# A change to a kernel

A Trainium2 kernel in raw Bass. Each change is traced through the code before it is run; then its result is given, and at the end why.

## The inputs

The reference program's inputs, by name, type and shape:

~~~text
L0_attn_x: float32 [32, 256, 128]
L0_attn_Wq: float32 [128, 128]
L0_attn_bq: float32 [128]
L0_attn_Wk: float32 [128, 128]
L0_attn_bk: float32 [128]
L0_attn_Wv: float32 [128, 128]
L0_attn_bv: float32 [128]
L0_attn_Wo: float32 [128, 128]
L0_attn_bo: float32 [128]
L0_ffn_gate_w: float32 [8, 128]
L0_ffn_gate_b: float32 [8]
L0_ffn_w1: float32 [8, 512, 128]
L0_ffn_b1: float32 [8, 512]
L0_ffn_w2: float32 [8, 128, 512]
L0_ffn_b2: float32 [8, 128]
L1_attn_W_qkv: float32 [128, 384]
L1_attn_b_qkv: float32 [384]
L1_attn_ln_w: float32 [128]
L1_attn_ln_b: float32 [128]
L1_ffn_shared_w1: float32 [512, 128]
L1_ffn_shared_w2: float32 [128, 512]
L1_ffn_experts_w1: float32 [8, 512, 128]
L1_ffn_experts_w2: float32 [8, 128, 512]
L1_ffn_gate_w: float32 [8, 128]
~~~

## The kernel

This version passes the check below. Parts that the changes do not touch are left out, as marked.

~~~python
import concourse.bass as bass
from concourse import mybir
from contextlib import ExitStack
F32 = mybir.dt.float32
BF16 = mybir.dt.bfloat16
U32 = mybir.dt.uint32
I32 = mybir.dt.int32
ALU = mybir.AluOpType
ACT = mybir.ActivationFunctionType
AX = mybir.AxisListType
P = 128
B, S, D = 32, 256, 128
T = B * S
TT = 512
# ... lines 15 to 20 left out
HID = 512
HC = HID // P
# ... lines 23 to 33 left out
RND = 8
NB0 = -(-(NS + E - 1) // RND) * RND
NB1 = -(-(TOPK * NS + E - 1) // RND) * RND
# ... lines 37 to 48 left out
def beyond(t, ahead, n):
    return isinstance(t, int) and t + ahead >= n
def started(t, k):
    return not isinstance(t, int) or t >= k
# ... lines 53 to 63 left out
        ins = dve.bn_stats(st[:, j, :], rows[:, j, :])
# ... lines 65 to 68 left out
        ins = dve.bn_aggr(mv[:, j, :], st[:, j, :])
    return ins
def inverse_deviation(pool, mv, rstd, eps, mhalf, added, count):
    pool.tensor_tensor(rstd, mv[:, :, 1], eps[:], ALU.add).then_inc(added, 1)
    pool.wait_ge(added, count + 1)
    return pool.tensor_tensor(rstd, rstd, mhalf[:], ALU.pow)
def layer_kernel(nc, x, Wq, bq, Wk, bk, Wv, bv, Wo, bo, gate0_w, gate0_b, w1_0, b1_0, w2_0, b2_0,
# ... lines 76 to 90 left out
    with ctx:
        def sb(name, shape, dt=F32, c=ctx):
            return c.enter_context(nc.sbuf_tensor(name, shape, dt))
        def pb(name, shape, c, dt=F32):
            return c.enter_context(nc.psum_tensor(name, shape, dt))
        def sem(name):
            return ctx.enter_context(nc.semaphore(name))
        settled = sem("settled")
        ident = sb("ident", [P, P])
# ... lines 100 to 121 left out
        eb0 = sb("eb0", [P, NB0 + RND], I32)
        eb1 = sb("eb1", [P, NB1 + RND], I32)
# ... lines 124 to 129 left out
        def routing_tiles(pre, stack, top):
            r = Routing()
            r.lg = sb(pre + "_lg", [P, SUB, E], F32, stack)
            r.oh = [sb(f"{pre}_oh{i}", [P, SUB, E], F32, stack) for i in range(top)]
            r.hit = sb(pre + "_hit", [P, SUB, E], F32, stack) if top > 1 else r.oh[0]
            r.lg2 = sb(pre + "_lg2", [P, SUB, E], F32, stack) if top > 1 else None
            r.m = [sb(f"{pre}_m{i}", [P, SUB], F32, stack) for i in range(top)]
            r.c = [sb(f"{pre}_c{i}", [P, SUB], F32, stack) for i in range(top)]
            r.rowf = sb(pre + "_rowf", [P, SUB], F32, stack)
            r.rk = sb(pre + "_rk", [P, SUB, E], F32, stack)
            r.pick = sb(pre + "_pick", [P, SUB, E], F32, stack)
            return r
        def first_of_largest(dve, link, lg, oh, m, c, n):
            link(dve.tensor_reduce(m, lg[:], AX.X, ALU.max))
            link(dve.tensor_tensor(oh[:], lg[:], m.unsqueeze(2).broadcast_to([P, n, E]), ALU.is_equal))
            link(dve.tensor_tensor(oh[:], oh[:], prio[:].unsqueeze(1).broadcast_to([P, n, E]), ALU.mult))
            link(dve.tensor_reduce(c[:], oh[:], AX.X, ALU.max))
            link(dve.tensor_tensor(oh[:], oh[:], c[:].unsqueeze(2).broadcast_to([P, n, E]), ALU.is_equal))
# ... lines 148 to 154 left out
        def assign_rows(dve, link, rt, pG, free, rows):
            for j in range(SUB):
                link(dve.tensor_copy(rt.rk[:, j, :], free[:]))
                link(dve.tensor_tensor(free[:], free[:], pG[:, 1, 0, j * E:(j + 1) * E], ALU.add))
            link(dve.tensor_tensor(rt.rk[:], rt.rk[:], pG[:, 0, 0, :].rearrange("p (n e) -> p n e", e=E), ALU.add))
            for oh, row in zip(rt.oh, rows):
                link(dve.tensor_tensor(rt.pick[:], oh[:], rt.rk[:], ALU.mult))
                link(dve.tensor_reduce(rt.rowf[:], rt.pick[:], AX.X, ALU.add))
                link(dve.tensor_copy(row, rt.rowf[:]))
        LINKS0 = 5 + 2 * SUB + 1 + 3
        with ExitStack() as ph:
# ... lines 166 to 177 left out
            pX = pb("pX", [P, TT], ph)
            pQ = pb("pQ", [P, TT], ph)
            pK = pb("pK", [P, TT], ph)
            pV = pb("pV", [P, SUB, D], ph)
            pL = pb("pL", [P, SUB, E], ph)
            pW = pb("pW", [P, 4, P], ph)
            pG = pb("pG", [P, 2, 2, SUB * E], ph)
# ... lines 185 to 212 left out
            def _(sp):
# ... lines 214 to 221 left out
                def store_norm(t, s):
                    sp.dma_start(xn0_d[:, bass.ds(t * SUB, SUB), :], xn[:, s, :, :]).then_inc(a_xnd[s], 16)
                def body(t, q):
# ... lines 225 to 227 left out
                    sp.dma_start(xt[:, q, :, :], x_v[:, bass.ds(t * SUB, SUB), :]).then_inc(a_x[q], 16)
# ... lines 229 to 235 left out
            def _(pool):
                pool.memset(ones[:], 1.0).then_inc(a_const, 1)
                pool.memset(ident[:], 0.0).then_inc(a_const, 1)
# ... lines 239 to 244 left out
                for m in (ident, identb):
# ... lines 246 to 277 left out
                def body(t, s):
                    third_part(t, s, 0)
                    third_part(t, s, 1)
                    if not beyond(t, 3, NT):
# ... lines 282 to 286 left out
            def _(dve):
# ... lines 288 to 299 left out
                def norm(t, q):
# ... lines 301 to 305 left out
                    dve.tensor_copy(xn[:, s, :, D:DR].bitcast(U32),
                                    dest0[:, bass.ds(t * SUB, SUB)].unsqueeze(2))
# ... lines 308 to 311 left out
                def body(t, q):
# ... lines 313 to 317 left out
                    if not beyond(t, 2, NT):
                        norm(t + 2, (q + 2) % 4)
                    dve.wait_ge(a_v, t + 1)
                    dve.tensor_tensor(V[:, bass.ds(t * SUB, SUB), :], pV[:],
                                      bv_bc[:].unsqueeze(1).broadcast_to([P, SUB, D]), ALU.add)
                    dve.tensor_tensor(rt.lg[:], pL[:],
                                      gb_bc[:].unsqueeze(1).broadcast_to([P, SUB, E]), ALU.add)\
# ... lines 325 to 331 left out
                    if not beyond(t, 3, NT):
                        statistics(t + 3, (q + 3) % 4)
                def assign(t):
                    dve.wait_ge(a_cnt, t + 1)
                    assign_rows(dve, chain(dve, a_route, LINKS0 * t + 5), rt, pG, rows0,
                                [row0[:, bass.ds(t * SUB, SUB)]])
# ... lines 338 to 346 left out
            def _(pe):
                pe.wait_ge(a_w, 16 * WLOADS)
                pe.wait_ge(a_const, 7 + E)
                for n in range(4):
                    ins = nc.tensor.transpose(pW[:, n, :], wload[:, n, :], ident[:])
                ins.then_inc(a_wT, 1)
                for n in range(2):
                    ins = nc.tensor.transpose(pG[:, 0, n, 0:E], gload[:, n, :], ident[0:E, 0:E])
                ins.then_inc(a_wT, 1)
                pe.wait_ge(a_wTs, 3)
                def transpose(t, s):
                    pe.wait_ge(a_xn, t + 1)
                    if started(t, 1):
                        pe.wait_ge(a_xT, t)
                    for j in range(SUB):
                        ins = nc.tensor.transpose(pX[:, j * P:(j + 1) * P], xn[:, s, j, 0:D], ident[:])
                    ins.then_inc(a_tr, 1)
# ... lines 364 to 385 left out
            def _(act):
                def copy_x(t, s):
                    act.wait_ge(a_tr, t + 1)
                    if started(t, 2):
                        act.wait_ge(a_v, t - 1)
                    act.copy(xnT[:, s, :], pX[:]).then_inc(a_xT, 1)
                act.wait_ge(a_w, 16 * WLOADS)
                def body(t, s):
                    if not is_last(t, NT):
                        copy_x(t + 1, 1 - s)
# ... lines 396 to 400 left out
                    for n, (ps, bias) in enumerate(((pQ, bqc), (pK, bkc))):
                        act.wait_ge(a_q, 2 * t + n + 1)
                        act.activation(qf[:, n, :], ps[:], ACT.Identity, bias=bias[:]).then_inc(a_qf, 1)
                        act.activation(parts[:, s, n, 0, :], ps[:], ACT.Identity, bias=bias[:])\
# ... lines 405 to 407 left out
                def store(t, s):
                    for n, dst in enumerate((qs_d, ks_d)):
                        act.wait_ge(a_low, 2 * t + n + 1)
                        act.wait_ge(a_mid, 2 * t + n + 1)
                        act.dma_start(dst[:, :, bass.ds(t * TT, TT)].rearrange("a d t -> d a t"),
                                      parts[:, s, n, :, :]).then_inc(a_pd[s], 16)
                copy_x(0, 0)
# ... lines 415 to 425 left out
        def blocks(pre, calls, free, start, xs, eb, bs, nb, ph):
            fill = sb(pre + "fill", [P, E + SPARE, DR], F32, ph)
            cnt = sb(pre + "cnt", [P, E], F32, ph)
            need = sb(pre + "need", [P, E, NS * TOPK], F32, ph)
            nblk = sb(pre + "nblk", [P, E], F32, ph)
            end = [sb(f"{pre}end{i}", [P, E], F32, ph) for i in range(2)]
            past = sb(pre + "past", [P, nb, E], F32, ph)
            mine = sb(pre + "mine", [P, nb, E], F32, ph)
            first = sb(pre + "first", [P, nb, E], F32, ph)
            ebf = sb(pre + "ebf", [P, nb], F32, ph)
            bsf = sb(pre + "bsf", [P, nb], F32, ph)
            lanes = sb(pre + "lanes", [P, 1], F32, ph)
            padf = sb(pre + "padf", [P, E], F32, ph)
            pad = sb(pre + "pad", [P, E], U32, ph)
            def pad_steps(pool):
# ... lines 441 to 449 left out
                for e in range(E):
                    pool.indirect_dma_start(
                        out=xs, out_offset=bass.IndirectOffsetOnAxis(pad[:, e:e + 1], 0),
                        in_=fill[:, e, :], in_offset=None).then_inc(r_dma, 16)
                pool.wait_ge(r_dma, 16 * (E + 1) * (calls + 1))
            def table_steps(dve):
                link = chain(dve, r_link, calls * BLOCK_LINKS)
                dve.wait_ge(r_lane, calls + 1)
                link(dve.tensor_scalar(padf[:], free[:], lanes[:], None, ALU.add))
                dve.tensor_copy(pad[:], padf[:]).then_inc(r_pad, 1)
                link(dve.tensor_tensor(cnt[:], free[:], region[:], ALU.subtract))
                link(dve.tensor_tensor(need[:], cnt[:].unsqueeze(2).broadcast_to([P, E, NS * TOPK]),
                                       thr[:], ALU.is_gt))
                link(dve.tensor_reduce(nblk[:], need[:], AX.X, ALU.add))
                link(dve.tensor_copy(end[0][:], nblk[:]))
                cur, step = 0, 1
                while step < E:
                    a, b = end[cur], end[1 - cur]
                    dve.tensor_copy(b[:, 0:step], a[:, 0:step])
                    link(dve.tensor_tensor(b[:, step:], a[:, step:], a[:, 0:E - step], ALU.add))
                    cur, step = 1 - cur, 2 * step
                last = end[cur]
                link(dve.tensor_tensor(past[:], blk[:, 0:nb, :],
                                       last[:].unsqueeze(1).broadcast_to([P, nb, E]), ALU.is_ge))
                link(dve.tensor_reduce(ebf[:], past[:], AX.X, ALU.add))
                dve.memset(eb[:, nb:], 0)
                link(dve.tensor_scalar(eb[:, 0:nb], ebf[:], float(E - 1), None, ALU.min))
                dve.tensor_scalar(mine[:, :, 0:1], past[:, :, 0:1], -1.0, 1.0, ALU.mult, ALU.add)
                link(dve.tensor_tensor(mine[:, :, 1:E], past[:, :, 0:E - 1], past[:, :, 1:E], ALU.subtract))
                link(dve.tensor_tensor(nblk[:], last[:], nblk[:], ALU.subtract))
                link(dve.tensor_tensor(first[:], blk[:, 0:nb, :],
                                       nblk[:].unsqueeze(1).broadcast_to([P, nb, E]), ALU.subtract))
                link(dve.tensor_scalar(first[:], first[:], float(P), None, ALU.mult))
                link(dve.tensor_tensor(first[:], first[:], region[:].unsqueeze(1).broadcast_to([P, nb, E]),
                                       ALU.add))
                link(dve.tensor_tensor(first[:], first[:], mine[:], ALU.mult))
                link(dve.tensor_reduce(bsf[:], first[:], AX.X, ALU.add))
                link(dve.tensor_tensor(ebf[:], blk[:, 0:nb, 0], last[:, E - 1:E].broadcast_to([P, nb]),
                                       ALU.subtract))
                link(dve.tensor_scalar(ebf[:], ebf[:], float(P), float(E * REG), ALU.mult, ALU.add))
                link(dve.tensor_tensor(ebf[:], ebf[:], past[:, :, E - 1], ALU.mult))
                link(dve.tensor_tensor(bs[:], bsf[:], ebf[:], ALU.add))
            return pad_steps, table_steps
        with ExitStack() as ph:
# ... lines 494 to 504 left out
            R = sb("R", [P, 2, P], F32, ph)
# ... lines 506 to 508 left out
            pA = pb("pA", [P, 2, BG, P], ph)
            pB = pb("pB", [P, 2, 2, BG, P], ph)
            pO = pb("pO", [P, NBG, P], ph)
# ... lines 512 to 536 left out
            def _(sp):
                def load(h, s):
                    for i in range(NPART):
                        for j in range(NPART):
                            r = (NPART * i + j) * DK
                            sp.dma_start(qk[r:r + DK, s, 0, :], qs_d[i, bass.ds(h * DK, DK), :])\
                              .then_inc(b_qk[s], 16)
                    for i in range(NPART):
                        r = NPART * i * DK
                        sp.dma_start(qk[r:r + NPART * DK, s, 1, :],
                                     ks_d[:, bass.ds(h * DK, DK), :]).then_inc(b_qk[s], 16)
                def store(h, w, qh):
                    sp.wait_ge(b_oev, w + 1)
                    settle(sp, settled)
                    for c in range(BG):
                        sp.dma_start(oT_v[bass.ds(h, 1), :, :, c, qh, :].squeeze(0),
                                     Oev[32 * c:32 * c + DK, qh, :, :]).then_inc(b_od[qh], 16)
                def body(h, s):
# ... lines 555 to 557 left out
                    sp.dma_start(xr[:, s, :, :], xn0_d[:, bass.ds(h * SUB, SUB), :]).then_inc(b_xr[s], 16)
# ... lines 559 to 571 left out
            def _(pe):
# ... lines 573 to 582 left out
                def s2_group(n, u, s, j, g):
# ... lines 584 to 586 left out
                    for k in range(2):
                        for i, m in enumerate((mh, ml)):
                            nc.tensor.matmul(pB[:, g % 2, k, :, :], identb[:],
                                             m[:, j % 2, :].unsqueeze(1).broadcast_to([P, BG, P]),
# ... lines 591 to 646 left out
            def _(dve):
# ... lines 648 to 662 left out
                def part_sum(rows, g):
                    dve.tensor_reduce(Zg[:, :, g], rows.rearrange("p b q -> p q b"),
                                      AX.X, ALU.add).then_inc(b_part, 1)
# ... lines 666 to 674 left out
                def unit_sum(u, j):
# ... lines 676 to 678 left out
                    dve.tensor_reduce(Z[:], Zg[:], AX.X, ALU.add).then_inc(b_sum, 1)
# ... lines 680 to 683 left out
                def body(h, s):
                    if started(h, 2):
                        dve.wait_ge(b_sc[s], 32 * (h - s))
                    dve.tensor_copy(idx[:, s, :], row0[:, bass.ds(h * SUB, SUB)]).then_inc(b_idx, 1)
# ... lines 688 to 712 left out
            def _(act):
                def evac(h, qh):
# ... lines 715 to 718 left out
                    act.copy(Oev[:, qh, :, :], pO[:]).then_inc(b_oev, 1)
                def body(h, s):
                    if started(h, 2):
                        act.wait_ge(b_pv, 4 * (h - 1))
                    act.copy(Vh[:, s, :, :], V[:, :, bass.ds(h * DK, DK)]).then_inc(b_vh, 1)
# ... lines 724 to 739 left out
            def _(pool):
                def add_pairs(u, j):
# ... lines 742 to 744 left out
                    pool.tensor_tensor(pairs[:], Ex[:, j, 0:PAIRS, :], Ex[:, j, PAIRS:2 * PAIRS, :],
                                       ALU.add).then_inc(b_pair, 1)
                def body(h, s):
                    for j in range(4):
# ... lines 749 to 752 left out
                        pool.tensor_tensor(Ex[:, j, :, :], Ex[:, j, :, :],
                                           R[:, j % 2, :].unsqueeze(1).broadcast_to([P, B, P]),
# ... lines 755 to 759 left out
                        pool.indirect_dma_start(
                            out=xs0_d, out_offset=bass.IndirectOffsetOnAxis(idx[:, s, j:j + 1], 0),
# ... lines 762 to 767 left out
        w1T = sb("w1T", [P, 2 * E + 1, HID])
        w2T = sb("w2T", [P, 2 * E + 1, HC, D])
        b1c = sb("b1c", [P, E * HC])
# ... lines 771 to 778 left out
        with ExitStack() as ph:
            bo_bc = sb("bo_bc", [P, D], F32, ph)
            w1l = sb("w1l", [P, 4, HC, D], F32, ph)
            w2l = sb("w2l", [P, 4, HID], F32, ph)
            p1 = pb("p1", [P, 2, HID], ph)
            p2 = pb("p2", [P, 2, HC, D], ph)
            b1l = sb("b1l", [E * HC, P], F32, ph)
            pB1 = pb("pB1", [P, E * HC], ph)
            c_w = [sem(f"c_w{i}") for i in range(4)]
            c_b1 = sem("c_b1")
            c_b1T = sem("c_b1T")
            c_s = sem("c_s")
            c_tr = sem("c_tr")
            c_ev1 = sem("c_ev1")
            c_ev2 = sem("c_ev2")
            c_m = sem("c_m")
            SMALL = 8
            block = ph.enter_context(nc.Block())
            pad_steps, table_steps = blocks("r0", 0, rows0, T, xs0_d, eb0, bs0, NB0, ph)
            def groups(eng, one):
                for e in range(E):
                    one(e, e % 4, w1_0, w2_0, e)
                with eng.Fori(0, E // 4) as i:
                    for j in range(4):
                        one(E + 4 * i + j, j, w1_1, w2_1, 4 * i + j)
                one(2 * E, 0, None, None, 0)
            @block.sync
            def _(sp):
                sp.dma_start(b1l[:], b1_0.rearrange("e (c p) -> (e c) p", p=P)).then_inc(c_b1, 16)
                def one(k, s, w1, w2, e):
                    if started(k, 4):
                        sp.wait_ge(c_tr, k - 3)
                    a = sh_w1 if w1 is None else w1[e, :, :]
                    b = sh_w2 if w2 is None else w2[e, :, :]
                    sp.dma_start(w1l[:, s, :, :], a.rearrange("(c p) d -> p c d", p=P)).then_inc(c_w[s], 16)
                    sp.dma_start(w2l[:, s, :], b).then_inc(c_w[s], 16)
                groups(sp, one)
            @block.tensor
            def _(pe):
                def one(k, s, w1, w2, e):
                    pe.wait_ge(c_w[s], 8 * (k - s) + 32)
                    if started(k, 2):
                        pe.wait_ge(c_ev1, k - 1)
                        pe.wait_ge(c_ev2, k - 1)
                    for c in range(HC):
                        nc.tensor.transpose(p1[:, s % 2, c * P:(c + 1) * P], w1l[:, s, c, :], ident[:])
                        ins = nc.tensor.transpose(p2[:, s % 2, c, :], w2l[:, s, c * P:(c + 1) * P], ident[:])
                    ins.then_inc(c_tr, 1)
                groups(pe, one)
                pe.wait_ge(c_b1, 16)
                nc.tensor.transpose(pB1[:], b1l[:], ident[0:E * HC, 0:E * HC]).then_inc(c_b1T, 1)
            @block.scalar
            def _(act):
                act.dma_start(b2x[:], b2_0.partition_broadcast(P)).then_inc(c_s, 16)
                act.dma_start(bo_bc[:], bo.partition_broadcast(P)).then_inc(c_s, 16)
                act.dma_start(wqkv[:], W_qkv).then_inc(c_s, 16)
                act.dma_start(bqk1[:, 0:1], b_qkv[0:D].rearrange("(p a) -> p a", a=1)).then_inc(c_s, 16)
                act.dma_start(bqk1[:, 1:2], b_qkv[D:2 * D].rearrange("(p a) -> p a", a=1)).then_inc(c_s, 16)
                act.dma_start(bv1[:], b_qkv[2 * D:3 * D].partition_broadcast(P)).then_inc(c_s, 16)
                act.dma_start(lnw[:], ln_w.partition_broadcast(P)).then_inc(c_s, 16)
                act.dma_start(lnb[:], ln_b.partition_broadcast(P)).then_inc(c_s, 16)
                def one(k, s, w1, w2, e):
                    act.wait_ge(c_tr, k + 1)
                    act.copy(w1T[:, bass.ds(k, 1), :], p1[:, s % 2, :].unsqueeze(1)).then_inc(c_ev1, 1)
                groups(act, one)
                act.wait_ge(c_b1T, 1)
                act.copy(b1c[:], pB1[:])
            @block.vector
            def _(dve):
                table_steps(dve)
                def one(k, s, w1, w2, e):
                    dve.wait_ge(c_tr, k + 1)
                    dve.tensor_copy(w2T[:, bass.ds(k, 1), :, :], p2[:, s % 2, :, :].unsqueeze(1)).then_inc(c_ev2, 1)
                groups(dve, one)
                dve.wait_ge(c_s, 16 * SMALL)
                dve.tensor_tensor(b2x[:], b2x[:], bo_bc[:].unsqueeze(1).broadcast_to([P, E, D]), ALU.add)
            @block.gpsimd
            def _(pool):
                pad_steps(pool)
                link = chain(pool, c_m, 0)
                link(pool.memset(mdiag[:], 1.0))
                link(pool.memset(mcross[:], 1.0))
                link(pool.affine_select(out=mdiag[:], in_=mdiag[:], compare_op=ALU.is_ge, fill=0.0, base=0,
                                        pattern=[[1, P]], channel_multiplier=-1))
                link(pool.affine_select(out=mdiag[:], in_=mdiag[:], compare_op=ALU.is_ge, fill=0.0,
                                        base=SPAN - 1, pattern=[[-1, P]], channel_multiplier=1))
                link(pool.affine_select(out=mcross[:], in_=mcross[:], compare_op=ALU.is_ge, fill=0.0,
                                        base=SPAN - 1 - P, pattern=[[-1, P]], channel_multiplier=1))
        e_x = [sem(f"e_x{i}") for i in range(RND)]
# ... lines 868 to 876 stand in the diff
        def experts(pre, layer, xs, y, eb, bs, nb, k0):
# ... lines 878 to 889 stand in the diff
                block = ph.enter_context(nc.Block())
                loads = [0]
                def experts_of(eng, k):
                    loads[0] += 1
                    regs = [eng.alloc_register(f"{pre}e{loads[0]}_{j}") for j in range(RND + 2)]
                    eng.load(regs, eb[0:1, bass.ds(k, RND + 2)])
                    return [eng.snap(reg, donate=True, min_val=0, max_val=E - 1) for reg in regs]
                @block.sync
                def _(sp):
                    def body(k, q):
                        first = sp.value_load(bs[0:1, bass.ds(k, 1)], min_val=0, max_val=E * REG + (SPARE - 1) * P)
                        if started(k, RND):
                            sp.wait_ge(e_st[q], 16 // RND * (k0 + k - q))
                            settle(sp, settled)
                        sp.dma_start(xb[:, q, :], xs[bass.ds(first, P), :]).then_inc(e_x[q], 16)
                    sweep(sp, nb, body, RND)
                @block.gpsimd
                def _(pool):
                    def body(k, q):
                        pool.wait_ge(e_yb, k0 + k + 1)
                        settle(pool, settled)
                        pool.indirect_dma_start(
                            out=y, out_offset=bass.IndirectOffsetOnAxis(xb[:, q, D:DR].bitcast(U32), 0),
                            in_=yb[:, q, :], in_offset=None).then_inc(e_st[q], 16)
                    sweep(pool, nb, body, RND)
                    for q in range(RND):
                        pool.wait_ge(e_st[q], 16 // RND * (k0 + nb))
                @block.tensor
                def _(pe):
                    def transpose_x(k, q):
                        pe.wait_ge(e_x[q], 16 // RND * (k0 + k - q) + 16)
# ... lines 921 to 942 stand in the diff
                            ins = nc.tensor.matmul(pY[q % 2][:].unsqueeze(1), hT[:, q % 2, c, :],
                                                   w2L[:, bass.ds(e, 1), c, :],
                                                   start=(c == 0), stop=(c == HC - 1))
                        ins.then_inc(e_y, 1)
                    def body(k, q):
# ... lines 948 to 966 stand in the diff
                    def copy_x(k, q):
                        act.wait_ge(e_xp, k0 + k + 1)
# ... lines 969 to 1007 stand in the diff
                            dve.wait_ge(e_st[q], 16 // RND * (k0 + k - q))
                        if layer == 0:
                            ins = dve.tensor_tensor(yb[:, q, :].unsqueeze(1), pY[q % 2][:].unsqueeze(1),
                                                    b2x[:, bass.ds(e, 1), :], ALU.add)
                        else:
# ... lines 1013 to 1025 stand in the diff
            rt = routing_tiles("d", ph, TOPK)
            idx = sb("d_idx", [P, 4, TOPK, SUB], U32, ph)
            oT = sb("d_oT", [P, 2, TT], F32, ph)
            ye = sb("d_ye", [P, 2, SUB, D], F32, ph)
            acc = sb("d_acc", [P, 4, SUB, D], F32, ph)
            xn = sb("d_xn", [P, 4, TOPK, SUB, DR], F32, ph)
            xnT = sb("d_xnT", [P, 2, TT], F32, ph)
            st = sb("d_st", [P, SUB, 6], F32, ph)
            mv = sb("d_mv", [P, SUB, 2], F32, ph)
            rs = sb("d_rs", [P, SUB], F32, ph)
            st2 = sb("d_st2", [P, SUB, 6], F32, ph)
            mv2 = sb("d_mv2", [P, SUB, 2], F32, ph)
            rs2 = sb("d_rs2", [P, SUB], F32, ph)
            qkT = sb("d_qkT", [P, 2, TT], F32, ph)
            v = sb("d_v", [P, SUB, D], F32, ph)
            sm = sb("d_sm", [P, 2, 3, P], F32, ph)
            o = sb("d_o", [P, SUB, D], F32, ph)
            hT = sb("d_hT", [P, HC, TT], F32, ph)
            pC = pb("d_pC", [P, SUB, D], ph)
            pL = pb("d_pL", [P, SUB, E], ph)
            pH = pb("d_pH", [P, 2, TT], ph)
            pM = pb("d_pM", [P, 2, TT], ph)
            pG = pM[:, 1, 3 * P:4 * P].rearrange("p (a b n) -> p a b n", a=2, b=2)
            pV = pb("d_pV", [P, SUB, D], ph)
            pY = pb("d_pY", [P, SUB, D], ph)
            d_x = [sem(f"d_x{i}") for i in range(4)]
            d_agg = sem("d_agg")
            d_agg2 = sem("d_agg2")
            d_st2 = sem("d_st2s")
            d_copy = sem("d_copy")
            d_hit = sem("d_hit")
            d_cnt = sem("d_cnt")
            d_route = sem("d_route")
            d_sc = [sem(f"d_sc{i}") for i in range(4)]
            d_wo = sem("d_wo")
            d_sum = sem("d_sum")
            d_x1 = sem("d_x1s")
            d_st = sem("d_sts")
            d_ve = sem("d_ve")
            d_rs = sem("d_rss")
            d_xn = sem("d_xns")
            d_tr = sem("d_tr")
            d_xT = sem("d_xTs")
            d_lg = sem("d_lg")
            d_lgs = sem("d_lgs")
            d_up = sem("d_up")
            d_h = sem("d_h")
            d_y = sem("d_y")
            d_qk = sem("d_qk")
            d_qks = sem("d_qks")
            d_v = sem("d_vp")
            d_vs = sem("d_vs")
            d_s = sem("d_s")
            d_sm = sem("d_sms")
            d_o = sem("d_op")
            d_os = sem("d_os")
            d_ve2 = sem("d_ve2")
            d_rs2 = sem("d_rs2s")
            d_ln = sem("d_ln")
            d_ys = sem("d_ys")
            d_acc = sem("d_accs")
            d_x2 = [sem(f"d_x2{i}") for i in range(4)]
            WS = 2 * E
            LINKS = 3
            LINKS1 = 2 * 5 + 3 + 2 * SUB + 1 + 3 * TOPK
            block = ph.enter_context(nc.Block())
            @block.sync
            def _(sp):
                def store(t, q):
                    sp.wait_ge(d_acc, t + 1)
                    settle(sp, settled)
                    sp.dma_start(x2_d[:, bass.ds(t * SUB, SUB), :], acc[:, q, :, :]).then_inc(d_x2[q], 16)
                def body(t, q):
                    if started(t, 4):
                        sp.wait_ge(d_x2[q], 4 * (t - q))
                        settle(sp, settled)
                    if started(t, 2):
                        sp.wait_ge(d_wo, t - 1)
                        settle(sp, settled)
                        sp.wait_ge(d_sum, t - 1)
                        settle(sp, settled)
                    sp.dma_start(oT[:, q % 2, :], oT_d[:, bass.ds(t * TT, TT)]).then_inc(d_x[q], 16)
                    sp.dma_start(ye[:, q % 2, :, :], y0_v[:, bass.ds(t * SUB, SUB), :]).then_inc(d_x[q], 16)
                    sp.dma_start(acc[:, q, :, :], x_v[:, bass.ds(t * SUB, SUB), :]).then_inc(d_x[q], 16)
# ... lines 1110 to 1117 left out
            def _(pe):
# ... lines 1119 to 1127 left out
                def transpose(t, q):
                    pe.wait_ge(d_xn, t + 1)
                    for j in range(SUB):
                        ins = nc.tensor.transpose(pC[:, j, :], xn[:, q, 0, j, 0:D], ident[:])
                    ins.then_inc(d_tr, 1)
# ... lines 1133 to 1140 left out
                def up(t, s, c):
                    if c >= 2:
                        pe.wait_ge(d_h, HC * t + c - 1)
                    elif started(t, 1):
                        pe.wait_ge(d_h, HC * t)
                    nc.tensor.matmul(pH[:, c % 2, :], w1T[:, WS, c * P:(c + 1) * P], xnT[:, s, :],
                                     start=True, stop=True).then_inc(d_up, 1)
                def body(t, q):
# ... lines 1149 to 1151 left out
                    up(t, s, 0)
                    up(t, s, 1)
# ... lines 1154 to 1159 left out
                    up(t, s, 2)
                    up(t, s, 3)
# ... lines 1162 to 1175 left out
                    pe.wait_ge(d_h, HC * (t + 1))
                    if started(t, 1):
                        pe.wait_ge(d_ys, t)
                    for j in range(SUB):
                        for c in range(HC):
                            ins = nc.tensor.matmul(pY[:, j, :], hT[:, c, j * P:(j + 1) * P],
                                                   w2T[:, WS, c, :], start=(c == 0), stop=(c == HC - 1))
# ... lines 1183 to 1202 left out
            def _(act):
                def copy_xT(t, q):
# ... lines 1205 to 1209 left out
                    act.copy(xnT[:, s, :], pC[:].rearrange("p j n -> p (j n)")).then_inc(d_xT, 1)
                    act.copy(xn[:, q, 1, :, 0:D], xn[:, q, 0, :, 0:D]).then_inc(d_copy, 1)
                def silu(t, c):
                    if started(t, 1) and c == 0:
                        act.wait_ge(d_y, t)
                    act.wait_ge(d_up, HC * t + c + 1)
                    act.activation(hT[:, c, :], pH[:, c % 2, :], ACT.Silu).then_inc(d_h, 1)
                def body(t, q):
# ... lines 1218 to 1221 left out
                    for i in range(2):
                        act.wait_ge(d_qk, 2 * t + i + 1)
                        act.activation(qkT[:, i, :], pM[:, i, :], ACT.Identity,
                                       bias=bqk1[:, i:i + 1]).then_inc(d_qks, 1)
# ... lines 1226 to 1232 left out
            def _(dve):
                def first_sum(t, q):
                    s = q % 2
                    dve.wait_ge(d_x[q], 12 * (t - q) + 48)
                    dve.tensor_tensor(acc[:, q, :, :], acc[:, q, :, :], ye[:, s, :, :], ALU.add).then_inc(d_sum, 1)
                    dve.wait_ge(d_wo, t + 1)
                    dve.wait_ge(d_sum, t + 1)
                    dve.tensor_tensor(acc[:, q, :, :], pC[:], acc[:, q, :, :], ALU.add).then_inc(d_x1, 1)
                    dve.wait_ge(d_x1, t + 1)
                    row_statistics(dve, st[:], mv[:], acc[:, q, :, :], d_st, t, settled).then_inc(d_agg, 1)
                def norm(t, q):
# ... lines 1244 to 1246 left out
                    for i in range(TOPK):
                        dve.tensor_copy(xn[:, q, i, :, D:DR].bitcast(U32),
                                        dest1[:, i, bass.ds(t * SUB, SUB)].unsqueeze(2))
# ... lines 1250 to 1253 left out
                def choose(t):
# ... lines 1255 to 1260 left out
                    link(dve.tensor_tensor(rt.lg2[:], rt.lg2[:], rt.lg[:], ALU.add))
                    first_of_largest(dve, link, rt.lg2, rt.oh[1], rt.m[1][:], rt.c[1], SUB)
                    link(dve.tensor_tensor(rt.hit[:], rt.oh[0][:], rt.oh[1][:], ALU.add))
                    dve.sem_inc(d_hit, 1)
                    for i in range(TOPK):
                        dve.tensor_copy(top1[:, i, bass.ds(t * SUB, SUB)], rt.m[i][:])
# ... lines 1267 to 1270 left out
                def finish(t, q):
# ... lines 1272 to 1277 left out
                    link(dve.tensor_tensor(o[:], o[:], lnw[:].unsqueeze(1).broadcast_to([P, SUB, D]), ALU.mult))
                    link(dve.tensor_tensor(o[:], o[:], lnb[:].unsqueeze(1).broadcast_to([P, SUB, D]), ALU.add))
                    dve.wait_ge(d_ys, t + 1)
                    dve.tensor_tensor(acc[:, q, :, :], acc[:, q, :, :], o[:], ALU.add).then_inc(d_acc, 1)
                def body(t, q):
# ... lines 1283 to 1291 left out
                    dve.tensor_tensor(v[:], pV[:], bv1[:].unsqueeze(1).broadcast_to([P, SUB, D]),
                                      ALU.add).then_inc(d_vs, 1)
                    for b in range(2):
                        dve.wait_ge(d_s, 2 * t + b + 1)
                        sc = pM[:, b, :].rearrange("p (n q) -> p n q", q=P)
                        dve.scalar_tensor_tensor(
                            sm[:, b, 0:2, :], sc[:, 0:2, :], SCALE1,
                            mdiag[:].unsqueeze(1).broadcast_to([P, 2, P]),
# ... lines 1300 to 1305 left out
                    dve.tensor_tensor(acc[:, q, :, :], pY[:], acc[:, q, :, :], ALU.add).then_inc(d_ys, 1)
# ... lines 1307 to 1318 left out
            def _(pool):
# ... lines 1320 to 1322 left out
                def scatter(t, q):
# ... lines 1324 to 1326 left out
                    for i in range(TOPK):
                        for j in range(SUB):
                            pool.indirect_dma_start(
                                out=xs1_d, out_offset=bass.IndirectOffsetOnAxis(idx[:, q, i, j:j + 1], 0),
# ... lines 1331 to 1353 left out
        with ExitStack() as ph:
# ... lines 1355 to 1368 left out
            def _(sp):
                def body(t, s):
# ... lines 1371 to 1373 left out
                    sp.dma_start(acc[:, s, :, :], x2_d[:, bass.ds(t * SUB, SUB), :]).then_inc(f_x[s], 16)
                    sp.dma_start(ye[:, s, :, :, :], y1_v[:, bass.ds(t * SUB, SUB), :, :]).then_inc(f_x[s], 16)
                sweep(sp, NT, body, 4)
            @block.vector
            def _(dve):
                def gates_of(t, s):
                    if started(t, 4):
                        dve.wait_ge(f_2, t - 3)
                    for i in range(TOPK):
                        ins = dve.tensor_copy(gt[:, s, i, :], gate[:, i, bass.ds(t * SUB, SUB)])
                    ins.then_inc(f_i, 1)
                def body(t, s):
                    dve.wait_ge(f_i, t + 1)
                    dve.wait_ge(f_x[s], 8 * (t - s) + 32)
                    for i, done in enumerate((f_1, f_2)):
                        for j in range(SUB):
                            ins = dve.scalar_tensor_tensor(acc[:, s, j, :], ye[:, s, j, i, :],
                                                           gt[:, s, i, j:j + 1], acc[:, s, j, :],
                                                           ALU.mult, ALU.add)
# ... lines 1393 to 1395 left out
                    if not beyond(t, 2, NT):
# ... lines 1397 to 1400 left out
                link(dve.tensor_scalar(gate[:, 1, :], low[:], 1.0, None, ALU.add))
# ... lines 1402 to 1407 left out
            def _(act):
                def body(t, s):
                    act.wait_ge(f_2, t + 1)
                    act.dma_start(out_v[:, bass.ds(t * SUB, SUB), :], acc[:, s, :, :]).then_inc(f_out[s], 16)
# ... lines 1412 to 1436 left out
~~~

## The check

Each version is built for the chip and then run in the instruction-level simulator with its race detector on. The run must end, and the outputs must be finite and agree with the reference within bounds. A version can fail by a data race, a semaphore race, a deadlock, NaN or inf, wrong values, a read of memory that it has not written, or a refusal by the build. The simulator fills memory that was never written with NaN and refuses most reads of bytes that still belong to an earlier tile.

## Change 1, to the kernel above

~~~diff
--- before.py
+++ after.py
@@ -868,9 +868,9 @@
         e_xp = sem("e_xp")
         e_xT = sem("e_xT")
         e_u = sem("e_u")
-        e_hb = sem("e_hb")
-        e_hp = sem("e_hp")
-        e_hT = sem("e_hT")
+        e_w = sem("e_w")
+        e_ha = sem("e_ha")
+        e_hd = sem("e_hd")
         e_y = sem("e_y")
         e_yb = sem("e_yb")
         e_st = [sem(f"e_st{i}") for i in range(RND)]
@@ -878,12 +878,11 @@
             with ExitStack() as ph:
                 xb = sb(pre + "xb", [P, RND, DR], F32, ph)
                 xT = sb(pre + "xT", [P, 2, P], F32, ph)
-                hb = sb(pre + "hb", [P, 2, HID], F32, ph)
+                w1s = sb(pre + "w1s", [P, 2, HID], F32, ph)
                 hT = sb(pre + "hT", [P, 2, HC, P], F32, ph)
                 yb = sb(pre + "yb", [P, RND, D], F32, ph)
                 pX = [pb(f"{pre}pX{i}", [P, P], ph) for i in range(2)]
-                pU = [pb(f"{pre}pU{i}", [P, HID], ph) for i in range(2)]
-                pT = [pb(f"{pre}pT{i}", [P, HC, P], ph) for i in range(2)]
+                pU = [pb(f"{pre}pU{i}", [P, 2, HID], ph) for i in range(2)]
                 pY = [pb(f"{pre}pY{i}", [P, D], ph) for i in range(2)]
                 w1L = w1T[:, layer * E:(layer + 1) * E, :]
                 w2L = w2T[:, layer * E:(layer + 1) * E, :, :]
@@ -921,22 +920,21 @@
                         if started(k, 2):
                             pe.wait_ge(e_xT, k0 + k - 1)
                         nc.tensor.transpose(pX[q % 2][:], xb[:, q, 0:D], ident[:]).then_inc(e_xp, 1)
-                    def up(k, q, e):
+                    def up(k, q):
                         pe.wait_ge(e_xT, k0 + k + 1)
+                        pe.wait_ge(e_w, k0 + k + 1)
                         if started(k, 2):
-                            pe.wait_ge(e_hb, k0 + k - 1)
-                        nc.tensor.matmul(pU[q % 2][:].unsqueeze(1), xT[:, q % 2, :], w1L[:, bass.ds(e, 1), :],
-                                         start=True, stop=True).then_inc(e_u, 1)
-                    def transpose_h(k, q):
-                        pe.wait_ge(e_hb, k0 + k + 1)
-                        if started(k, 2):
-                            pe.wait_ge(e_hT, k0 + k - 1)
+                            pe.wait_ge(e_ha, k0 + k - 1)
+                            if layer == 0:
+                                pe.wait_ge(e_hd, k - 1)
                         for c in range(HC):
-                            ins = nc.tensor.transpose(pT[q % 2][:, c, :], hb[:, q % 2, c * P:(c + 1) * P],
-                                                      ident[:])
-                        ins.then_inc(e_hp, 1)
+                            ins = nc.tensor.matmul(pU[q % 2][:, c // 2, c % 2 * P:(c % 2 + 1) * P], w1s[:, q % 2, c * P:(c + 1) * P],
+                                                   xT[:, q % 2, :], start=True, stop=True)
+                        ins.then_inc(e_u, 1)
                     def down(k, q, e):
-                        pe.wait_ge(e_hT, k0 + k + 1)
+                        pe.wait_ge(e_ha, k0 + k + 1)
+                        if layer == 0:
+                            pe.wait_ge(e_hd, k + 1)
                         if started(k, 2):
                             pe.wait_ge(e_yb, k0 + k - 1)
                         for c in range(HC):
@@ -948,19 +946,14 @@
                         if q == 0:
                             es[:] = experts_of(pe, k)
                         if not beyond(k, 2, nb):
-                            up(k + 2, (q + 2) % RND, es[q + 2])
-                        if not beyond(k, 3, nb):
-                            transpose_x(k + 3, (q + 3) % RND)
+                            transpose_x(k + 2, (q + 2) % RND)
                         if not beyond(k, 1, nb):
-                            transpose_h(k + 1, (q + 1) % RND)
+                            up(k + 1, (q + 1) % RND)
                         down(k, q, es[q])
-                    es = experts_of(pe, 0)
+                    es = [None] * (RND + 2)
                     transpose_x(0, 0)
                     transpose_x(1, 1)
-                    up(0, 0, es[0])
-                    transpose_x(2, 2)
-                    up(1, 1, es[1])
-                    transpose_h(0, 0)
+                    up(0, 0)
                     sweep(pe, nb, body, RND)
                 @block.scalar
                 def _(act):
@@ -969,39 +962,44 @@
                         if started(k, 2):
                             act.wait_ge(e_u, k0 + k - 1)
                         act.copy(xT[:, q % 2, :], pX[q % 2][:]).then_inc(e_xT, 1)
-                    def leave_up(k, q):
+                    def leave_up(k, q, e):
                         act.wait_ge(e_u, k0 + k + 1)
                         if started(k, 2):
-                            act.wait_ge(e_hp, k0 + k - 1)
+                            act.wait_ge(e_y, k0 + k - 1)
                         if layer == 0:
-                            ins = act.copy(hb[:, q % 2, :], pU[q % 2][:])
+                            for c in range(HC // 2):
+                                ins = act.activation(hT[:, q % 2, c, :], pU[q % 2][:, 0, c * P:(c + 1) * P], ACT.Relu,
+                                                     bias=b1c[:, bass.ds(e * HC + c, 1)])
                         else:
-                            ins = act.activation(hb[:, q % 2, :], pU[q % 2][:], ACT.Silu)
-                        ins.then_inc(e_hb, 1)
+                            ins = act.activation(hT[:, q % 2, :, :].rearrange("p (a c) t -> p a (c t)", a=2),
+                                                 pU[q % 2][:, :, 0:2 * P], ACT.Silu)
+                        ins.then_inc(e_ha, 1)
                     def body(k, q):
+                        if layer == 0 and q == 0:
+                            es[:] = experts_of(act, k)
                         if not beyond(k, 2, nb):
-                            leave_up(k + 2, (q + 2) % RND)
-                        if not beyond(k, 3, nb):
-                            copy_x(k + 3, (q + 3) % RND)
+                            copy_x(k + 2, (q + 2) % RND)
+                        if not beyond(k, 1, nb):
+                            leave_up(k + 1, (q + 1) % RND, es[q + 1])
+                    es = [None] * (RND + 2) if layer == 1 else experts_of(act, 0)
                     copy_x(0, 0)
                     copy_x(1, 1)
-                    leave_up(0, 0)
-                    copy_x(2, 2)
-                    leave_up(1, 1)
+                    leave_up(0, 0, es[0])
                     sweep(act, nb, body, RND)
                 @block.vector
                 def _(dve):
-                    def leave_h(k, q, e):
-                        dve.wait_ge(e_hp, k0 + k + 1)
+                    def stage_w(k, q, e):
+                        if started(k, 2):
+                            dve.wait_ge(e_u, k0 + k - 1)
+                        dve.tensor_copy(w1s[:, q % 2, :].unsqueeze(1), w1L[:, bass.ds(e, 1), :]).then_inc(e_w, 1)
+                    def leave_up(k, q, e):
+                        dve.wait_ge(e_u, k0 + k + 1)
                         if started(k, 2):
                             dve.wait_ge(e_y, k0 + k - 1)
-                        if layer == 0:
-                            for c in range(HC):
-                                ins = dve.tensor_scalar(hT[:, q % 2, c, :], pT[q % 2][:, c, :],
-                                                        b1c[:, bass.ds(e * HC + c, 1)], 0.0, ALU.add, ALU.max)
-                        else:
-                            ins = dve.tensor_copy(hT[:, q % 2, :, :], pT[q % 2][:])
-                        ins.then_inc(e_hT, 1)
+                        for c in range(HC // 2, HC):
+                            ins = dve.tensor_scalar(hT[:, q % 2, c, :], pU[q % 2][:, 1, c % 2 * P:(c % 2 + 1) * P],
+                                                    b1c[:, bass.ds(e * HC + c, 1)], 0.0, ALU.add, ALU.max)
+                        ins.then_inc(e_hd, 1)
                     def finish(k, q, e):
                         dve.wait_ge(e_y, k0 + k + 1)
                         if started(k, RND):
@@ -1013,13 +1011,18 @@
                             ins = dve.tensor_copy(yb[:, q, :], pY[q % 2][:])
                         ins.then_inc(e_yb, 1)
                     def body(k, q):
-                        if layer == 0 and q == 0:
+                        if q == 0:
                             es[:] = experts_of(dve, k)
-                        if not beyond(k, 1, nb):
-                            leave_h(k + 1, (q + 1) % RND, es[q + 1])
+                        if layer == 0 and not beyond(k, 1, nb):
+                            leave_up(k + 1, (q + 1) % RND, es[q + 1])
+                        if not beyond(k, 2, nb):
+                            stage_w(k + 2, (q + 2) % RND, es[q + 2])
                         finish(k, q, es[q])
-                    es = [None] * (RND + 1) if layer == 1 else experts_of(dve, 0)
-                    leave_h(0, 0, es[0])
+                    es = experts_of(dve, 0)
+                    stage_w(0, 0, es[0])
+                    stage_w(1, 1, es[1])
+                    if layer == 0:
+                        leave_up(0, 0, es[0])
                     sweep(dve, nb, body, RND)
         experts("x0", 0, xs0_d, y0_d, eb0, bs0, NB0, 0)
         with ExitStack() as ph:
~~~

### Trace

1. The hunks in order.
- Hunk 1: semaphores `e_hb`, `e_hp`, `e_hT` become `e_w`, `e_ha`, `e_hd`.
- Hunk 2: SBUF `hb` becomes `w1s` [P, 2, HID]; `pT` goes; each `pU[i]` grows from [P, HID] to [P, 2, HID].
- Hunk 3: `up` becomes four matmuls, `w1s` stationary, `xT` moving; `transpose_h` goes; `down` waits on `e_ha` and `e_hd`.
- Hunk 4: PE body is `transpose_x(k+2)`, `up(k+1)`, `down(k)`; `es` starts as None.
- Hunk 5: ACT `leave_up` writes `hT` from `pU`; DVE gains `stage_w` and its own `leave_up`.
- Hunk 6: DVE body and prologue; `experts_of(dve, ...)` now runs in both layers.

2. PSUM space. `pU[i]` holds 2 × 512 × 4 = 4096 bytes, two banks each. `pX` 512 bytes twice, `pY` 512 bytes twice. At one bank each: 2 + 4 + 2 = 8 banks. The old set was `pX` 2, `pU` 2, `pT` 2, `pY` 2, also 8. The count does not grow. `w1s` has the size of `hb`.

3. Shapes and values in `up`. For c = 0..3 the output is `pU[:, c//2, (c%2)*128 : +128]`: (0, 0:128), (0, 128:256), (1, 0:128), (1, 128:256). The stationary `w1s[:, q%2, c*P:(c+1)*P]` is [D, 128 hidden], the moving `xT[:, q%2, :]` is [D, 128 rows]. The product is [hidden, rows], the layout `down` takes as `hT[:, q%2, c, :]`. Does the second `start=True` in a bank spoil the first result? The Trainium skill, page "PSUM — Partial Sum Buffer", states that a first matmul clears the written-bits over the bank, not the data; nothing accumulates here, so both halves keep their values.

4. Readers of `pU`. Layer 0, ACT: c = 0, 1 reads `[:, 0, c*P:(c+1)*P]`, bias column `e*HC + c`, Relu. DVE: c = 2, 3 reads `[:, 1, 0:128]` and `[:, 1, 128:256]`, add then max with 0. The bias is per partition, which is the hidden unit, as `b1c` was used before. Layer 1: `pU[:, :, 0:2*P]` is [P, 2, 256]; `hT` rearranged with a=2 is [P, 2, 256], row a holding c = 2a, 2a+1. These match. Columns 256:512 are never written and never read.

5. Bank collision? ACT and DVE both start after `e_u >= k+1`. The same page warns that two engines on one bank collide, reads included. ACT reads row 0 and DVE row 1, 2048 bytes apart, so different banks for a tile of two full banks. PE meanwhile touches `pX`, `pY` and the other `pU`. `up(k+2)` rewrites this `pU` only after `e_ha >= k0+k+1` and, in layer 0, `e_hd >= k+1`. In layer 1 ACT is the only reader and `e_ha` suffices.

6. Do the bursts signal completely? `up` puts `e_u` on the last matmul; the Trainium skill, page "TensorE: Matmul & The Clock Gate", states that matmuls start and end in program order. ACT's two activations and DVE's two `tensor_scalar` write disjoint `hT` chunks, the increment on the last, on engines whose queues are strict FIFO; the removed `leave_h` used that form for four.

7. `w1s`. Written by `stage_w(k)` from `w1T`, filled in an earlier block. `up(k)` waits `e_w >= k0+k+1`. Prologue: `stage_w(0)`, `stage_w(1)` give k0+1, k0+2. `stage_w(2)` rewrites slot 0 after `e_u >= k0+1`, so `up(0)` is done. A middle trip, k = 10: waits `e_u >= k0+9`, the completion of `up(8)`, the last reader of slot 0. Every read has its writer first.

8. `hT`. `leave_up(k)` on either engine waits `e_y >= k0+k-1`, the end of `down(k-2)`, last reader of slot k%2. `down(k)` waits `e_ha >= k0+k+1` and `e_hd >= k+1`. `xT`: `copy_x(k)` waits `e_u >= k0+k-1`, and `up(k-2)` is still the reader that increments it. The removed waits on `e_hb`, `e_hp`, `e_hT` guarded only `hb`, `pT`, `pU` and `hT`; the last two are covered above.

9. Counts. `up`, `copy_x`, `stage_w`, ACT `leave_up` each run nb times per layer: prologue 1 or 2, then guarded by `beyond`. Last trips: at k = nb-2 `up(nb-1)` runs, `stage_w(nb)` is skipped; at k = nb-1 only `down` and `finish`. So `e_w`, `e_ha`, `e_u` end layer 0 at NB0. `e_hd` counts only in layer 0, where k0 = 0, so its waits without k0 agree. The layer-1 call and `sweep` are left out.

10. Deadlock? Trip 0. PE: `transpose_x(0)`, `(1)`, then `up(0)` needs `e_xT` 1 (ACT `copy_x(0)`) and `e_w` 1. ACT `leave_up(0)` and DVE `leave_up(0)` follow. PE body 0: `transpose_x(2)` needs `e_xT` 1; `up(1)` needs `e_xT` 2, `e_w` 2, both from prologues; `down(0)` needs `e_ha` 1, `e_hd` 1. ACT body 0: `copy_x(2)` needs `e_xp` 3, `e_u` 1; `leave_up(1)` needs `e_u` 2. DVE body 0: `leave_up(1)`, `stage_w(2)` needs `e_u` 1, `finish(0)` needs `e_y` 1.

11. General trip k. PE `up(k+1)` needs `stage_w(k+1)` from DVE body k-1, which sits behind `leave_up(k)`, needing `up(k)` and `down(k-2)`, both earlier on PE. `down(k)` needs `leave_up(k)` from bodies k-1 and `finish(k-2)`. `transpose_x(k+2)` needs `copy_x(k)` and the load of block k+2, which waits the scatter of block k-6. Every wait points to earlier work; no cycle.

12. Expert indices. `es` holds RND+2 = 10 values from k at q == 0. `stage_w` uses `es[q+2]`, at most index 9; ACT `es[q+1]`, at most 8. The last load starts at nb-8 and reads to nb+2, inside `eb` of nb+8 columns, tail zeroed by `dve.memset(eb[:, nb:], 0)`. PE's None list is refilled at q == 0 before `down` uses `es[0]`. In layer 1 ACT passes None, unused on the Silu branch. DVE's list is real in both layers.

13. Legality. The stationary operand is now a static slice; the dynamic expert index moved to a DVE read of `w1L[:, bass.ds(e, 1), :]`, shape [P, 1, 512] on both sides. Each DVE op has one PSUM input. New is ACT's bias at a register offset, `b1c[:, bass.ds(e*HC + c, 1)]`, a [P, 1] fp32 SBUF column. Whether the build takes a register-addressed bias, and whether ten expert registers fit on ACT, the Trainium skill does not say; the printed lines show no rule broken. ACT's reads of `eb` and `b1c` follow the block that wrote them.

14. No fault follows from the printed lines. The riskiest new access is the parallel ACT and DVE read of one `pU` and its reuse by PE, closed by the separate rows 0 and 1 and by `pe.wait_ge(e_ha, k0 + k - 1)` with `pe.wait_ge(e_hd, k - 1)`. The open point is the dynamic bias on ACT, which would show as a build refusal. The forecast is a pass.

Verdict before the run: it passes the check (chance of passing: 66 in 100).

### Result

The version passed the check. It also gave the right result on a Trainium2 chip.

## Why change 1 passed

A near version failed with a data race:

~~~text
PsumBankConflict: PSUM bank conflict (core 0): DVE READ(x0pU0) and the earlier Activation READ(x0pU0) both use PSUM bank 2, partitions 0-31, and nothing orders them: the earlier instruction is Activation instruction #445 and engine DVE is only synchronized with Activation instructions through #443.
Prior Instruction I-9539 : ACT Activation out=[dt.float32@x0hT_set:[[1024, 128], [1, 128]]] in=[dt.float32@x0pU0_set:[[512, 128], [1, 128]], dt.float32@b1c_set:R[Activation_tmp_9537][[32, 128], [1, 1]], 1, 0] func=ActivationFunctionType.Relu 
[cut]
~~~

From that version to this one:

~~~diff
--- before.py
+++ after.py
@@ -883,5 +883,5 @@
                 yb = sb(pre + "yb", [P, RND, D], F32, ph)
                 pX = [pb(f"{pre}pX{i}", [P, P], ph) for i in range(2)]
-                pU = [pb(f"{pre}pU{i}", [P, HC, P], ph) for i in range(2)]
+                pU = [pb(f"{pre}pU{i}", [P, 2, HID], ph) for i in range(2)]
                 pY = [pb(f"{pre}pY{i}", [P, D], ph) for i in range(2)]
                 w1L = w1T[:, layer * E:(layer + 1) * E, :]
@@ -929,5 +929,5 @@
                                 pe.wait_ge(e_hd, k - 1)
                         for c in range(HC):
-                            ins = nc.tensor.matmul(pU[q % 2][:, c, :], w1s[:, q % 2, c * P:(c + 1) * P],
+                            ins = nc.tensor.matmul(pU[q % 2][:, c // 2, c % 2 * P:(c % 2 + 1) * P], w1s[:, q % 2, c * P:(c + 1) * P],
                                                    xT[:, q % 2, :], start=True, stop=True)
                         ins.then_inc(e_u, 1)
@@ -969,8 +969,9 @@
                         if layer == 0:
                             for c in range(HC // 2):
-                                ins = act.activation(hT[:, q % 2, c, :], pU[q % 2][:, c, :], ACT.Relu,
+                                ins = act.activation(hT[:, q % 2, c, :], pU[q % 2][:, 0, c * P:(c + 1) * P], ACT.Relu,
                                                      bias=b1c[:, bass.ds(e * HC + c, 1)])
                         else:
-                            ins = act.activation(hT[:, q % 2, :, :], pU[q % 2][:], ACT.Silu)
+                            ins = act.activation(hT[:, q % 2, :, :].rearrange("p (a c) t -> p a (c t)", a=2),
+                                                 pU[q % 2][:, :, 0:2 * P], ACT.Silu)
                         ins.then_inc(e_ha, 1)
                     def body(k, q):
@@ -997,5 +998,5 @@
                             dve.wait_ge(e_y, k0 + k - 1)
                         for c in range(HC // 2, HC):
-                            ins = dve.tensor_scalar(hT[:, q % 2, c, :], pU[q % 2][:, c, :],
+                            ins = dve.tensor_scalar(hT[:, q % 2, c, :], pU[q % 2][:, 1, c % 2 * P:(c % 2 + 1) * P],
                                                     b1c[:, bass.ds(e * HC + c, 1)], 0.0, ALU.add, ALU.max)
                         ins.then_inc(e_hd, 1)
~~~

The version holds at the layer-0 split of `leave_up`. ACT and DVE both wait for `e_u >= k0 + k + 1` and, from k = 2 on, for `e_y >= k0 + k - 1`, both raised by PE, and then read the same `pU[q % 2]`, with no wait on each other.

The rule comes from the Trainium skill, page "PSUM — Partial Sum Buffer": two engines on one bank and quadrant collide, reads against reads and disjoint columns included.

In the near version `pU` was `[P, HC, P]`: 4 × 128 × 4 = 2048 bytes, one bank. ACT read chunks 0 and 1 and DVE chunks 2 and 3 of it. The message names that pair: a DVE read and the Relu activation I-9539 on `x0pU0`, row 512, both in bank 2, unordered. By that page two such reads, where they overlap in time on a chip, raise `PSUM_COLLISION` and mostly return wrong data (not run).

The line `pU = [pb(f"{pre}pU{i}", [P, 2, HID], ph) ...]` makes each tile 4096 bytes, two banks. The matmul writes row `c // 2`, ACT reads row 0, DVE row 1, 2048 bytes apart. The engines stay unordered but share no bank. PSUM totals 2 + 4 + 2 = 8 banks. The original kernel gave `pU` one reader, ACT. Reuse by `up(k+2)` is held by the `e_ha` and `e_hd` waits.

The trace in hindsight. Step 5 decided it: it asked about reads against reads in one bank and closed it on rows 0 and 1, 2048 bytes apart, the very point on which the near version failed. Step 13 errs in two harmless details: the copy in `stage_w` has no PSUM input, so each DVE op has at most one, and the old stationary operand `xT[:, q % 2, :]` was already static, the expert index having sat on the moving operand. Steps 9 and 12 rested on the left-out `sweep` and layer-1 call; step 2 assumed one bank per small tile, and step 5 a bank-aligned `pU`. The run settles both doubts of step 13: the build takes a register-addressed bias on ACT, also visible in the near version's I-9539, and the ten expert registers fit.

To carry over. When the evacuation of one PSUM tile is split between ScalarE and VectorE behind the same semaphore, compute the byte offset of each engine's slice and check that they fall in different 2 KiB banks; disjoint columns of one bank are not enough. Then recount the banks against 8.
